# A change to a kernel

A Trainium2 kernel in Tile for eight cores. Each change is traced through the code before it is run; then its result is given, and at the end why.

## The inputs

From the reference program:

~~~python
kernel_name = 'mk_xattn_seq_d1_seqx_r2_ee4a18'
~~~

The reference program's inputs, by name, type and shape, before any split over the cores:

~~~text
x: bfloat16 [32, 512, 512]
ctx_1024: bfloat16 [32, 77, 512]
L0_xattn_norm_w: bfloat16 [512]
L0_xattn_Wq: bfloat16 [512, 512]
L0_xattn_Wkv: bfloat16 [1024, 512]
L0_xattn_Wo: bfloat16 [512, 512]
~~~

## The kernel

This version passes the check below.

~~~python
import numpy as np
import concourse.bass as bass
import concourse.tile as tile
from concourse import mybir
from concourse.libnrt import (
    PhysicalAddress,
    get_dma_mask_from_physical,
    logical_to_physical_core_id,
)
BF = mybir.dt.bfloat16
F32 = mybir.dt.float32
ALU = mybir.AluOpType
ACT = mybir.ActivationFunctionType
ET = mybir.EngineType
NB = 4
T = 512
D = 512
S = 77
H = 16
HD = 32
G = 4
SCALE = 1.0 / float(np.sqrt(HD))
EPS = 1e-6
def input_shard_spec():
    return {}
def _tables():
    half = HD // 2
    inv = 1.0 / 10000.0 ** (np.arange(half, dtype=np.float64) / half)
    freq = np.concatenate([inv, inv])
    fr = np.tile(freq, 4)
    c = np.arange(T)
    t = 4 * (c % 128) + c // 128
    ang = fr[:, None] * t[None, :]
    kk = np.arange(S)
    angk = fr[:, None] * kk[None, :]
    R = np.zeros((HD, HD))
    for d in range(half):
        R[d, d + half] = -1.0
        R[d + half, d] = 1.0
    Rb = np.kron(np.eye(4), R)
    cols = [
        np.eye(128),
        Rb.T,
        Rb,
        np.ones((128, 32)),
        np.cos(angk),
        np.sin(angk),
        np.cos(ang),
        np.sin(ang),
    ]
    return np.concatenate(cols, axis=1).astype(np.float32)
def kernel(tc: tile.TileContext, ins: dict, outs: list) -> None:
    nc = tc.nc
    x, ctx = ins["x"], ins["ctx_1024"]
    nw, wq, wkv, wo = (ins["L0_xattn_" + n] for n in ("norm_w", "Wq", "Wkv", "Wo"))
    out = outs[0]
    import ml_dtypes
    tab_np = _tables().astype(ml_dtypes.bfloat16)
    tab_d = nc.inline_tensor(tab_np, name="rope_tables")
    NT = tab_np.shape[1]
    pid = nc.sync.partition_id()
    from contextlib import ExitStack
    with ExitStack() as st:
        const = st.enter_context(tc.sbuf_pool(name="const", bufs=1))
        setup_cm = tc.sbuf_pool(name="setup", bufs=2)
        work = setup_cm.__enter__()
        ps_s = st.enter_context(tc.psum_pool(name="ps_s", bufs=1))
        ps = st.enter_context(tc.psum_pool(name="ps", bufs=4))
        recv = const.tile([128, 7, NB, 4 * D], BF, name="recv")
        tab = const.tile([128, NT], BF, name="tab")
        ident = tab[:, 0:128]
        RbT = tab[:, 128:256]
        Rb = tab[:, 256:384]
        ones = tab[:, 384:416]
        cosk = tab[:, 416 : 416 + S]
        sink = tab[:, 416 + S : 416 + 2 * S]
        o = 416 + 2 * S
        cosq = tab[:, o : o + T]
        sinq = tab[:, o + T : o + 2 * T]
        nc.scalar.preload_act_table_set("natural_log_exp_and_others")
        x_sb = const.tile([128, NB, 4, D], BF, name="x_sb")
        ctx_sb = work.tile([S, NB, D], BF, name="ctx_sb", bufs=1)
        nw_sb = const.tile([128, 4], BF, name="nw_sb")
        nc.scalar.dma_start(out=tab[:], in_=tab_d[:, :])
        nc.sync.dma_start(
            out=ctx_sb[:],
            in_=ctx[bass.ds(pid * NB, NB)].rearrange("b s d -> s b d"),
        )
        for b in range(NB):
            nc.sync.dma_start(
                out=x_sb[:, b],
                in_=x[bass.ds(pid * NB + b, 1)].rearrange("o (p j) d -> p (o j) d", j=4),
            )
        with nc.allow_non_contiguous_dma(reason="512 norm weights"):
            nc.scalar.dma_start(out=nw_sb[:], in_=nw.rearrange("(k p) -> p k", p=128))
        nwf = const.tile([128, 4], F32, name="nwf")
        nc.vector.tensor_copy(out=nwf[:], in_=nw_sb[:])
        wT = {}
        for nm, src in (("k", wkv[0:D, :]), ("q", wq), ("v", wkv[D : 2 * D, :]), ("o", wo)):
            raw = work.tile([128, 4, D], BF, name="wraw")
            nc.scalar.dma_start(out=raw[:], in_=src.rearrange("(n p) d -> p n d", p=128))
            w = const.tile([128, 4, D], BF, name="w" + nm)
            wT[nm] = w
            for k in range(4):
                pt = ps.tile([128, D], BF, name="mm")
                for n in range(4):
                    nc.tensor.transpose(pt[:, n * 128 : (n + 1) * 128], raw[:, n, k * 128 : (k + 1) * 128], ident)
                if nm == "q":
                    nc.vector.tensor_scalar(out=w[:, k, :], in0=pt[:], scalar1=nwf[:, k : k + 1], scalar2=None, op0=ALU.mult)
                elif k % 2:
                    nc.vector.tensor_copy(out=w[:, k, :], in_=pt[:])
                else:
                    nc.scalar.copy(out=w[:, k, :], in_=pt[:])
        ctxT = const.tile([128, 4, NB, S], BF, name="ctxT")
        for b in range(NB):
            pt = ps.tile([128, 4, 128], BF, name="mm")
            for k in range(4):
                nc.tensor.transpose(pt[:, k, 0:S], ctx_sb[:, b, k * 128 : (k + 1) * 128], ident[0:S, 0:S])
            nc.vector.tensor_copy(out=ctxT[:, :, b, :], in_=pt[:, :, 0:S])
        K1 = const.tile([128, G, NB, S], BF, name="K1")
        K2 = const.tile([128, G, NB, S], BF, name="K2")
        cb = cosk.unsqueeze(1).to_broadcast([128, NB, S])
        sb_ = sink.unsqueeze(1).to_broadcast([128, NB, S])
        for g in range(G):
            pk = ps.tile([128, NB, S], F32, name="mm")
            for k in range(4):
                nc.tensor.matmul(pk[:], lhsT=wT["k"][:, k, g * 128 : (g + 1) * 128], rhs=ctxT[:, k], start=k == 0, stop=k == 3)
            kb = work.tile([128, NB, S], BF, name="kb")
            nc.scalar.copy(out=kb[:], in_=pk[:])
            pr = ps.tile([128, NB, S], F32, name="mm")
            nc.tensor.matmul(pr[:], lhsT=RbT, rhs=kb[:], start=True, stop=True)
            t1 = work.tile([128, NB, S], BF, name="t1")
            t2 = work.tile([128, NB, S], BF, name="t2")
            nc.vector.tensor_tensor(out=t1[:], in0=kb[:], in1=cb, op=ALU.mult)
            nc.vector.tensor_tensor(out=t2[:], in0=pr[:], in1=sb_, op=ALU.mult)
            nc.vector.tensor_tensor(out=K1[:, g], in0=t1[:], in1=t2[:], op=ALU.add)
            p2 = ps.tile([128, NB, S], F32, name="mm")
            nc.tensor.matmul(p2[:], lhsT=Rb, rhs=K1[:, g], start=True, stop=True)
            nc.scalar.copy(out=K2[:, g], in_=p2[:])
        V = const.tile([S, NB, D], BF, name="V")
        for b in range(NB):
            pv = ps.tile([S, D], F32, name="mm")
            for k in range(4):
                nc.tensor.matmul(pv[:], lhsT=ctxT[:, k, b, :], rhs=wT["v"][:, k, :], start=k == 0, stop=k == 3)
            nc.vector.tensor_copy(out=V[:, b, :], in_=pv[:])
        ss = const.tile([128, NB, 4], F32, name="ss")
        rr = const.tile([128, NB, 4], F32, name="rr")
        mhalf = const.tile([128, 4], F32, name="mhalf")
        nc.gpsimd.memset(mhalf[:], -0.5)
        for b in range(NB):
            for j in range(4):
                junk = work.tile([128, D], BF, name="junk")
                nc.scalar.activation(out=junk[:], in_=x_sb[:, b, j, :], func=ACT.Square, accum_out=ss[:, b, j : j + 1])
            nc.gpsimd.tensor_scalar(out=rr[:, b, :], in0=ss[:, b, :], scalar1=1.0 / D, scalar2=EPS, op0=ALU.mult, op1=ALU.add)
            nc.gpsimd.tensor_tensor(out=rr[:, b, :], in0=rr[:, b, :], in1=mhalf[:], op=ALU.pow)
        setup_cm.__exit__(None, None, None)
        work = st.enter_context(tc.sbuf_pool(name="work", bufs=2, reuse_waits="tile"))
        with tc.collective(replica_groups=[list(range(8))], shared_outs=[recv[:]], sems=NB) as cc:
            for b in range(NB):
                xT = work.tile([128, 4, T], BF, name="xT")
                for j in range(4):
                    xn = work.tile([128, D], BF, name="xn")
                    nc.vector.tensor_scalar(out=xn[:], in0=x_sb[:, b, j, :], scalar1=rr[:, b, j : j + 1], scalar2=None, op0=ALU.mult)
                    pt = ps.tile([128, 4, 128], BF, name="mm")
                    for k in range(4):
                        nc.tensor.transpose(pt[:, k, :], xn[:, k * 128 : (k + 1) * 128], ident)
                    nc.vector.tensor_copy(out=xT[:, :, j * 128 : (j + 1) * 128], in_=pt[:])
                oT = work.tile([128, G, T], BF, name="oT")
                for g in range(G):
                    pq = ps.tile([128, T], F32, name="mm")
                    for k in range(4):
                        nc.tensor.matmul(pq[:], lhsT=wT["q"][:, k, g * 128 : (g + 1) * 128], rhs=xT[:, k, :], start=k == 0, stop=k == 3)
                    qb = work.tile([128, T], BF, name="qb")
                    nc.vector.tensor_copy(out=qb[:], in_=pq[:])
                    A = work.tile([128, T], BF, name="A")
                    B = work.tile([128, T], BF, name="B")
                    nc.vector.tensor_tensor(out=A[:], in0=qb[:], in1=cosq, op=ALU.mult)
                    nc.gpsimd.tensor_tensor(out=B[:], in0=qb[:], in1=sinq, op=ALU.mult)
                    sc = ps_s.tile([S, 4, T], F32, name="sc")
                    for h in range(4):
                        r = slice(32 * h, 32 * h + 32)
                        nc.tensor.matmul(sc[:, h, :], lhsT=K1[r, g, b, :], rhs=A[r, :], start=True, stop=False)
                    for h in range(4):
                        r = slice(32 * h, 32 * h + 32)
                        nc.tensor.matmul(sc[:, h, :], lhsT=K2[r, g, b, :], rhs=B[r, :], start=False, stop=True)
                    P = work.tile([S, 4, T], BF, name="P")
                    nc.scalar.activation(out=P[:], in_=sc[:], func=ACT.Exp, scale=SCALE)
                    den = ps.tile([128, T], F32, name="mm")
                    num = ps.tile([128, T], F32, name="mm")
                    for h in range(4):
                        r = slice(32 * h, 32 * h + 32)
                        nc.tensor.matmul(den[r, :], lhsT=ones[0:S, :], rhs=P[:, h, :], start=True, stop=True, tile_position=(0, 32 * h))
                    for h in range(4):
                        r = slice(32 * h, 32 * h + 32)
                        c0 = g * 128 + 32 * h
                        nc.tensor.matmul(num[r, :], lhsT=V[:, b, c0 : c0 + 32], rhs=P[:, h, :], start=True, stop=True, tile_position=(0, 32 * h))
                    lnd = work.tile([128, T], F32, name="lnd")
                    nc.scalar.activation(out=lnd[:], in_=den[:], func=ACT.Ln)
                    rden = work.tile([128, T], BF, name="rden")
                    nc.scalar.activation(out=rden[:], in_=lnd[:], func=ACT.Exp, scale=-1.0)
                    nc.vector.tensor_tensor(out=oT[:, g, :], in0=num[:], in1=rden[:], op=ALU.mult)
                y = work.tile([128, 4, D], BF, name="y")
                for j in range(4):
                    po = ps.tile([128, D], F32, name="mm")
                    for g in range(G):
                        nc.tensor.matmul(po[:], lhsT=oT[:, g, j * 128 : (j + 1) * 128], rhs=wT["o"][:, g, :], start=g == 0, stop=g == 3)
                    nc.vector.tensor_tensor(out=y[:, j, :], in0=po[:], in1=x_sb[:, b, j, :], op=ALU.add)
                for arm in tc.SwitchCoreId([ET.Pool, ET.SP], n=128):
                    rank = arm.logical % 8
                    base = arm.logical - rank
                    if rank:
                        dst = logical_to_physical_core_id(base, arm.node_id_4)
                        pa = PhysicalAddress.from_phys(dst, node_id=arm.node_id_4)
                        cc.remote_dma(
                            recv[:, rank - 1, b, :],
                            y[:].rearrange("p j d -> p (j d)"),
                            remote_sem=cc.sems[b],
                            pid=pa.pnc,
                            routing_id=pa.rid,
                            dma_engine_mask=get_dma_mask_from_physical(int(arm), dst),
                        )
                    else:
                        if b == 0:
                            cc.wait_entry_barrier(synchronizes=[recv[:]])
                        nc.sync.dma_start(
                            out=out[b].rearrange("(p j) d -> p (j d)", j=4),
                            in_=y[:].rearrange("p j d -> p (j d)"),
                        )
                        inc = 0
                        for r in range(1, 8):
                            src = logical_to_physical_core_id(base + r, arm.node_id_4)
                            inc += bin(get_dma_mask_from_physical(src, int(arm))).count("1")
                        cc.wait_inc(cc.sems[b], inc, acquire=[recv[:, :, b, :]])
                        for r in range(1, 8):
                            nc.sync.dma_start(
                                out=out[r * NB + b].rearrange("(p j) d -> p (j d)", j=4),
                                in_=recv[:, r - 1, b, :],
                            )
~~~

## The check

Each version is built for the chip and then run in the instruction-level simulator with its race detector on. The run must end, and the outputs must be finite and agree with the reference within bounds. A version can fail by a data race, a semaphore race, a deadlock, NaN or inf, wrong values, a read of memory that it has not written, or a refusal by the build. The simulator fills memory that was never written with NaN and refuses most reads of bytes that still belong to an earlier tile. Tile gives a tile its slot at its first write; tiles of one tag take their slots in the order in which the code first writes them, while other ready work may be reordered; a deadlock over slots is found when the kernel is built.

## Change 1, to the kernel above

~~~diff
--- before.py
+++ after.py
@@ -62,177 +62,289 @@
     from contextlib import ExitStack
     with ExitStack() as st:
         const = st.enter_context(tc.sbuf_pool(name="const", bufs=1))
-        setup_cm = tc.sbuf_pool(name="setup", bufs=2)
-        work = setup_cm.__enter__()
+        work = st.enter_context(tc.sbuf_pool(name="work", bufs=2))
         ps_s = st.enter_context(tc.psum_pool(name="ps_s", bufs=1))
-        ps = st.enter_context(tc.psum_pool(name="ps", bufs=4))
+        ps = st.enter_context(tc.psum_pool(name="ps", bufs=1))
         recv = const.tile([128, 7, NB, 4 * D], BF, name="recv")
         tab = const.tile([128, NT], BF, name="tab")
         ident = tab[:, 0:128]
         RbT = tab[:, 128:256]
-        Rb = tab[:, 256:384]
         ones = tab[:, 384:416]
         cosk = tab[:, 416 : 416 + S]
         sink = tab[:, 416 + S : 416 + 2 * S]
         o = 416 + 2 * S
         cosq = tab[:, o : o + T]
         sinq = tab[:, o + T : o + 2 * T]
-        nc.scalar.preload_act_table_set("natural_log_exp_and_others")
         x_sb = const.tile([128, NB, 4, D], BF, name="x_sb")
-        ctx_sb = work.tile([S, NB, D], BF, name="ctx_sb", bufs=1)
+        ctx_sb = work.tile([S, NB, D], BF, name="P")
         nw_sb = const.tile([128, 4], BF, name="nw_sb")
+        nwf = const.tile([128, 4], F32, name="nwf")
+        ss = const.tile([128, NB, 4], F32, name="ss")
+        rr = const.tile([128, NB, 4], F32, name="rr")
+        mhalf = const.tile([128, 4], F32, name="mhalf")
+        ctxT = const.tile([128, 4, NB, S], BF, name="ctxT")
+        K1 = const.tile([128, G, NB, S], BF, name="K1")
+        K2 = const.tile([128, G, NB, S], BF, name="K2")
+        V = const.tile([S, NB, D], BF, name="V")
+        wT = {n: const.tile([128, 4, D], BF, name="w" + n) for n in "kqvo"}
+        raw = {}
+        for nm, tag in (("k", "y"), ("q", "y"), ("v", "oT"), ("o", "oT")):
+            raw[nm] = work.tile([128, 4, D], BF, name=tag)
+        wsrc = {"k": wkv[0:D, :], "q": wq, "v": wkv[D : 2 * D, :], "o": wo}
+        def load_w(eng, nm):
+            eng.dma_start(out=raw[nm][:], in_=wsrc[nm].rearrange("(n p) d -> p n d", p=128))
+        def load_x(b):
+            nc.sync.dma_start(
+                out=x_sb[:, b],
+                in_=x[bass.ds(pid * NB + b, 1)].rearrange("o (p j) d -> p (o j) d", j=4),
+            )
         nc.scalar.dma_start(out=tab[:], in_=tab_d[:, :])
+        load_w(nc.scalar, "k")
+        load_w(nc.scalar, "q")
+        with nc.allow_non_contiguous_dma(reason="512 norm weights"):
+            nc.gpsimd.dma_start(out=nw_sb[:], in_=nw.rearrange("(k p) -> p k", p=128))
         nc.sync.dma_start(
             out=ctx_sb[:],
             in_=ctx[bass.ds(pid * NB, NB)].rearrange("b s d -> s b d"),
         )
-        for b in range(NB):
-            nc.sync.dma_start(
-                out=x_sb[:, b],
-                in_=x[bass.ds(pid * NB + b, 1)].rearrange("o (p j) d -> p (o j) d", j=4),
-            )
-        with nc.allow_non_contiguous_dma(reason="512 norm weights"):
-            nc.scalar.dma_start(out=nw_sb[:], in_=nw.rearrange("(k p) -> p k", p=128))
-        nwf = const.tile([128, 4], F32, name="nwf")
-        nc.vector.tensor_copy(out=nwf[:], in_=nw_sb[:])
-        wT = {}
-        for nm, src in (("k", wkv[0:D, :]), ("q", wq), ("v", wkv[D : 2 * D, :]), ("o", wo)):
-            raw = work.tile([128, 4, D], BF, name="wraw")
-            nc.scalar.dma_start(out=raw[:], in_=src.rearrange("(n p) d -> p n d", p=128))
-            w = const.tile([128, 4, D], BF, name="w" + nm)
-            wT[nm] = w
-            for k in range(4):
-                pt = ps.tile([128, D], BF, name="mm")
-                for n in range(4):
-                    nc.tensor.transpose(pt[:, n * 128 : (n + 1) * 128], raw[:, n, k * 128 : (k + 1) * 128], ident)
-                if nm == "q":
-                    nc.vector.tensor_scalar(out=w[:, k, :], in0=pt[:], scalar1=nwf[:, k : k + 1], scalar2=None, op0=ALU.mult)
-                elif k % 2:
-                    nc.vector.tensor_copy(out=w[:, k, :], in_=pt[:])
-                else:
-                    nc.scalar.copy(out=w[:, k, :], in_=pt[:])
-        ctxT = const.tile([128, 4, NB, S], BF, name="ctxT")
-        for b in range(NB):
-            pt = ps.tile([128, 4, 128], BF, name="mm")
-            for k in range(4):
-                nc.tensor.transpose(pt[:, k, 0:S], ctx_sb[:, b, k * 128 : (k + 1) * 128], ident[0:S, 0:S])
-            nc.vector.tensor_copy(out=ctxT[:, :, b, :], in_=pt[:, :, 0:S])
-        K1 = const.tile([128, G, NB, S], BF, name="K1")
-        K2 = const.tile([128, G, NB, S], BF, name="K2")
+        load_x(0)
+        load_w(nc.sync, "v")
+        load_w(nc.sync, "o")
+        for b in range(1, NB):
+            load_x(b)
         cb = cosk.unsqueeze(1).to_broadcast([128, NB, S])
         sb_ = sink.unsqueeze(1).to_broadcast([128, NB, S])
-        for g in range(G):
-            pk = ps.tile([128, NB, S], F32, name="mm")
+        rot = ["m0", "m1", "m2", "m3"]
+        cnt = [0]
+        lim = [4]
+        def bank(shape, dt):
+            t = ps.tile(shape, dt, name=rot[cnt[0] % lim[0]])
+            cnt[0] += 1
+            return t
+        def copy(eng, o_, i_):
+            if eng is nc.scalar:
+                eng.copy(out=o_, in_=i_)
+            else:
+                eng.tensor_copy(out=o_, in_=i_)
+        def w_trans(nm, k, eng):
+            pt = bank([128, D], BF)
+            for n in range(4):
+                nc.tensor.transpose(pt[:, n * 128 : (n + 1) * 128], raw[nm][:, n, k * 128 : (k + 1) * 128], ident)
+            if nm == "q":
+                if eng is nc.scalar:
+                    nc.scalar.activation(out=wT[nm][:, k, :], in_=pt[:], func=ACT.Copy, scale=nwf[:, k : k + 1])
+                else:
+                    nc.vector.tensor_scalar(out=wT[nm][:, k, :], in0=pt[:], scalar1=nwf[:, k : k + 1], scalar2=None, op0=ALU.mult)
+            else:
+                copy(eng, wT[nm][:, k, :], pt[:])
+        def ctx_trans(b, eng):
+            pt = bank([128, 4, 128], BF)
+            for k in range(4):
+                nc.tensor.transpose(pt[:, k, 0:S], ctx_sb[:, b, k * 128 : (k + 1) * 128], ident[0:S, 0:S])
+            copy(eng, ctxT[:, :, b, :], pt[:, :, 0:S])
+        def keys(g):
+            pk = bank([128, NB, S], F32)
             for k in range(4):
                 nc.tensor.matmul(pk[:], lhsT=wT["k"][:, k, g * 128 : (g + 1) * 128], rhs=ctxT[:, k], start=k == 0, stop=k == 3)
             kb = work.tile([128, NB, S], BF, name="kb")
             nc.scalar.copy(out=kb[:], in_=pk[:])
-            pr = ps.tile([128, NB, S], F32, name="mm")
+            pr = bank([128, NB, S], F32)
             nc.tensor.matmul(pr[:], lhsT=RbT, rhs=kb[:], start=True, stop=True)
+            rb = work.tile([128, NB, S], BF, name="rb")
+            nc.scalar.copy(out=rb[:], in_=pr[:])
             t1 = work.tile([128, NB, S], BF, name="t1")
             t2 = work.tile([128, NB, S], BF, name="t2")
-            nc.vector.tensor_tensor(out=t1[:], in0=kb[:], in1=cb, op=ALU.mult)
-            nc.vector.tensor_tensor(out=t2[:], in0=pr[:], in1=sb_, op=ALU.mult)
-            nc.vector.tensor_tensor(out=K1[:, g], in0=t1[:], in1=t2[:], op=ALU.add)
-            p2 = ps.tile([128, NB, S], F32, name="mm")
-            nc.tensor.matmul(p2[:], lhsT=Rb, rhs=K1[:, g], start=True, stop=True)
-            nc.scalar.copy(out=K2[:, g], in_=p2[:])
-        V = const.tile([S, NB, D], BF, name="V")
-        for b in range(NB):
-            pv = ps.tile([S, D], F32, name="mm")
+            mul, add, sub = ALU.mult, ALU.add, ALU.subtract
+            nc.vector.tensor_tensor(out=K1[:, g], in0=kb[:], in1=cb, op=mul)
+            nc.vector.tensor_tensor(out=t1[:], in0=rb[:], in1=sb_, op=mul)
+            nc.vector.tensor_tensor(out=K1[:, g], in0=K1[:, g], in1=t1[:], op=add)
+            nc.vector.tensor_tensor(out=K2[:, g], in0=kb[:], in1=sb_, op=mul)
+            nc.vector.tensor_tensor(out=t2[:], in0=rb[:], in1=cb, op=mul)
+            nc.vector.tensor_tensor(out=K2[:, g], in0=K2[:, g], in1=t2[:], op=sub)
+        def values(b, eng):
+            pv = bank([S, D], F32)
             for k in range(4):
                 nc.tensor.matmul(pv[:], lhsT=ctxT[:, k, b, :], rhs=wT["v"][:, k, :], start=k == 0, stop=k == 3)
-            nc.vector.tensor_copy(out=V[:, b, :], in_=pv[:])
-        ss = const.tile([128, NB, 4], F32, name="ss")
-        rr = const.tile([128, NB, 4], F32, name="rr")
-        mhalf = const.tile([128, 4], F32, name="mhalf")
-        nc.gpsimd.memset(mhalf[:], -0.5)
-        for b in range(NB):
-            for j in range(4):
-                junk = work.tile([128, D], BF, name="junk")
-                nc.scalar.activation(out=junk[:], in_=x_sb[:, b, j, :], func=ACT.Square, accum_out=ss[:, b, j : j + 1])
+            copy(eng, V[:, b, :], pv[:])
+        def square(b, j, eng):
+            if eng is nc.scalar:
+                junk = work.tile([128, D], BF, name="junkA", bufs=1)
+                eng.activation(out=junk[:], in_=x_sb[:, b, j, :], func=ACT.Square, accum_out=ss[:, b, j : j + 1])
+            else:
+                junk = work.tile([128, D], BF, name="junkV", bufs=1)
+                eng.scalar_tensor_tensor(out=junk[:], in0=x_sb[:, b, j, :], scalar=1.0, in1=x_sb[:, b, j, :], op0=ALU.mult, op1=ALU.mult, accum_out=ss[:, b, j : j + 1])
+        def rstat(b):
             nc.gpsimd.tensor_scalar(out=rr[:, b, :], in0=ss[:, b, :], scalar1=1.0 / D, scalar2=EPS, op0=ALU.mult, op1=ALU.add)
             nc.gpsimd.tensor_tensor(out=rr[:, b, :], in0=rr[:, b, :], in1=mhalf[:], op=ALU.pow)
-        setup_cm.__exit__(None, None, None)
-        work = st.enter_context(tc.sbuf_pool(name="work", bufs=2, reuse_waits="tile"))
-        with tc.collective(replica_groups=[list(range(8))], shared_outs=[recv[:]], sems=NB) as cc:
+        xT = {}
+        oT = {}
+        y = {}
+        AB = {}
+        SC = {}
+        PP = {}
+        DN = {}
+        RD = {}
+        def x_norm(b, j):
+            xn = work.tile([128, D], BF, name="xn")
+            nc.vector.tensor_scalar(out=xn[:], in0=x_sb[:, b, j, :], scalar1=rr[:, b, j : j + 1], scalar2=None, op0=ALU.mult)
+            return xn
+        def x_trans(b, j, eng):
+            if j == 0:
+                xT[b] = work.tile([128, 4, T], BF, name="xT")
+            xn = x_norm(b, j)
+            pt = bank([128, 4, 128], BF)
+            for k in range(4):
+                nc.tensor.transpose(pt[:, k, :], xn[:, k * 128 : (k + 1) * 128], ident)
+            copy(eng, xT[b][:, :, j * 128 : (j + 1) * 128], pt[:])
+        def q_proj(u):
+            b, g = divmod(u, G)
+            pq = bank([128, T], F32)
+            for k in range(4):
+                nc.tensor.matmul(pq[:], lhsT=wT["q"][:, k, g * 128 : (g + 1) * 128], rhs=xT[b][:, k, :], start=k == 0, stop=k == 3)
+            A = work.tile([128, T], BF, name="A")
+            B = work.tile([128, T], BF, name="B")
+            nc.vector.tensor_tensor(out=A[:], in0=pq[:], in1=cosq, op=ALU.mult)
+            nc.vector.tensor_tensor(out=B[:], in0=pq[:], in1=sinq, op=ALU.mult)
+            AB[u] = (A, B)
+        def scores(u):
+            b, g = divmod(u, G)
+            sc = ps_s.tile([S, 4, T], F32, name="sc")
+            for Kx, Q, first in ((K1, AB[u][0], True), (K2, AB[u][1], False)):
+                for h in range(4):
+                    r = slice(32 * h, 32 * h + 32)
+                    nc.tensor.matmul(sc[:, h, :], lhsT=Kx[r, g, b, :], rhs=Q[r, :], start=first, stop=not first)
+            P = work.tile([S, 4, T], BF, name="P")
+            nc.scalar.activation(out=P[:], in_=sc[:], func=ACT.Exp, scale=SCALE)
+            PP[u] = P
+        def dennum(u):
+            b, g = divmod(u, G)
+            P = PP.pop(u)
+            den = ps.tile([128, T], F32, name="m2")
+            num = ps.tile([128, T], F32, name="m3")
+            for h in range(4):
+                r = slice(32 * h, 32 * h + 32)
+                nc.tensor.matmul(den[r, :], lhsT=ones[0:S, :], rhs=P[:, h, :], start=True, stop=True, tile_position=(0, 32 * h))
+            for h in range(4):
+                r = slice(32 * h, 32 * h + 32)
+                c0 = g * 128 + 32 * h
+                nc.tensor.matmul(num[r, :], lhsT=V[:, b, c0 : c0 + 32], rhs=P[:, h, :], start=True, stop=True, tile_position=(0, 32 * h))
+            nc.scalar.activation(out=den[:], in_=den[:], func=ACT.Ln)
+            rden = work.tile([128, T], BF, name="rden")
+            nc.scalar.activation(out=rden[:], in_=den[:], func=ACT.Exp, scale=-1.0)
+            RD[u] = (num, rden)
+        def o_mult(u):
+            b, g = divmod(u, G)
+            if g == 0:
+                oT[b] = work.tile([128, G, T], BF, name="oT")
+            num, rden = RD.pop(u)
+            nc.vector.tensor_tensor(out=oT[b][:, g, :], in0=num[:], in1=rden[:], op=ALU.mult)
+        def w_out(b, j):
+            if j == 0:
+                y[b] = work.tile([128, 4, D], BF, name="y")
+            po = bank([128, D], F32)
+            for g in range(G):
+                nc.tensor.matmul(po[:], lhsT=oT[b][:, g, j * 128 : (j + 1) * 128], rhs=wT["o"][:, g, :], start=g == 0, stop=g == 3)
+            nc.vector.tensor_tensor(out=y[b][:, j, :], in0=po[:], in1=x_sb[:, b, j, :], op=ALU.add)
+        def ship(cc, b, p):
+            j0 = p * JP
+            f = slice(j0 * D, (j0 + JP) * D)
+            sem = cc.sems[b * (4 // JP) + p]
+            def dst_rows(bb):
+                return out[bb].rearrange("(p j) d -> p j d", j=4)[:, j0 : j0 + JP, :]
+            for arm in tc.SwitchCoreId([ET.Pool, ET.SP], n=128):
+                rank = arm.logical % 8
+                base = arm.logical - rank
+                if rank:
+                    dst = logical_to_physical_core_id(base, arm.node_id_4)
+                    pa = PhysicalAddress.from_phys(dst, node_id=arm.node_id_4)
+                    cc.remote_dma(
+                        recv[:, rank - 1, b, f],
+                        y[b][:, j0 : j0 + JP].rearrange("p j d -> p (j d)"),
+                        remote_sem=sem,
+                        pid=pa.pnc,
+                        routing_id=pa.rid,
+                        dma_engine_mask=get_dma_mask_from_physical(int(arm), dst),
+                    )
+                else:
+                    if b == 0 and p == 0:
+                        cc.wait_entry_barrier(synchronizes=[recv[:]])
+                    nc.sync.dma_start(out=dst_rows(b), in_=y[b][:, j0 : j0 + JP])
+                    inc = 0
+                    for r in range(1, 8):
+                        src = logical_to_physical_core_id(base + r, arm.node_id_4)
+                        inc += bin(get_dma_mask_from_physical(src, int(arm))).count("1")
+                    cc.wait_inc(sem, inc, acquire=[recv[:, :, b, f]])
+                    for r in range(1, 8):
+                        nc.sync.dma_start(
+                            out=dst_rows(r * NB + b),
+                            in_=recv[:, r - 1, b, f].rearrange("p (j d) -> p j d", j=JP),
+                        )
+        JP = 2
+        with tc.collective(replica_groups=[list(range(8))], shared_outs=[recv[:]], sems=NB * (4 // JP)) as cc, \
+                tc.manual_schedule(engines={ET.PE, ET.Activation, ET.DVE, ET.Pool}):
+            va, ac = nc.vector, nc.scalar
+            nc.gpsimd.memset(mhalf[:], -0.5)
+            nc.scalar.preload_act_table_set("natural_log_exp_and_others")
+            nc.vector.tensor_copy(out=nwf[:], in_=nw_sb[:])
+            for k in range(4):
+                w_trans("k", k, (va, ac)[k % 2])
             for b in range(NB):
-                xT = work.tile([128, 4, T], BF, name="xT")
+                ctx_trans(b, (va, ac)[b % 2])
+            for j in range(4):
+                square(0, j, (va, ac)[j % 2])
+            rstat(0)
+            keys(0)
+            for k in range(4):
+                w_trans("q", k, (va, ac)[k % 2])
+            for j in range(4):
+                x_trans(0, j, (va, ac)[j % 2])
+            q_proj(0)
+            lim[0] = 2
+            filler = {
+                0: [lambda k=k: w_trans("v", k, (va, ac)[k % 2]) for k in range(4)] + [lambda: keys(1), lambda: values(0, va)],
+                1: [lambda: keys(2)] + [lambda j=j: square(1, j, va) for j in range(2)],
+                2: [lambda: keys(3)] + [lambda j=j: square(1, j, va) for j in range(2, 4)] + [lambda: rstat(1)],
+                3: [lambda k=k: w_trans("o", k, (va, ac)[k % 2]) for k in range(4)] + [lambda: values(1, va)],
+                6: [lambda: values(2, va)],
+                10: [lambda: values(3, va)],
+            }
+            NU = NB * G
+            sq = {4: 2, 5: 2, 8: 3, 9: 3}
+            xs = {}
+            for b in range(1, NB):
                 for j in range(4):
-                    xn = work.tile([128, D], BF, name="xn")
-                    nc.vector.tensor_scalar(out=xn[:], in0=x_sb[:, b, j, :], scalar1=rr[:, b, j : j + 1], scalar2=None, op0=ALU.mult)
-                    pt = ps.tile([128, 4, 128], BF, name="mm")
-                    for k in range(4):
-                        nc.tensor.transpose(pt[:, k, :], xn[:, k * 128 : (k + 1) * 128], ident)
-                    nc.vector.tensor_copy(out=xT[:, :, j * 128 : (j + 1) * 128], in_=pt[:])
-                oT = work.tile([128, G, T], BF, name="oT")
-                for g in range(G):
-                    pq = ps.tile([128, T], F32, name="mm")
-                    for k in range(4):
-                        nc.tensor.matmul(pq[:], lhsT=wT["q"][:, k, g * 128 : (g + 1) * 128], rhs=xT[:, k, :], start=k == 0, stop=k == 3)
-                    qb = work.tile([128, T], BF, name="qb")
-                    nc.vector.tensor_copy(out=qb[:], in_=pq[:])
-                    A = work.tile([128, T], BF, name="A")
-                    B = work.tile([128, T], BF, name="B")
-                    nc.vector.tensor_tensor(out=A[:], in0=qb[:], in1=cosq, op=ALU.mult)
-                    nc.gpsimd.tensor_tensor(out=B[:], in0=qb[:], in1=sinq, op=ALU.mult)
-                    sc = ps_s.tile([S, 4, T], F32, name="sc")
-                    for h in range(4):
-                        r = slice(32 * h, 32 * h + 32)
-                        nc.tensor.matmul(sc[:, h, :], lhsT=K1[r, g, b, :], rhs=A[r, :], start=True, stop=False)
-                    for h in range(4):
-                        r = slice(32 * h, 32 * h + 32)
-                        nc.tensor.matmul(sc[:, h, :], lhsT=K2[r, g, b, :], rhs=B[r, :], start=False, stop=True)
-                    P = work.tile([S, 4, T], BF, name="P")
-                    nc.scalar.activation(out=P[:], in_=sc[:], func=ACT.Exp, scale=SCALE)
-                    den = ps.tile([128, T], F32, name="mm")
-                    num = ps.tile([128, T], F32, name="mm")
-                    for h in range(4):
-                        r = slice(32 * h, 32 * h + 32)
-                        nc.tensor.matmul(den[r, :], lhsT=ones[0:S, :], rhs=P[:, h, :], start=True, stop=True, tile_position=(0, 32 * h))
-                    for h in range(4):
-                        r = slice(32 * h, 32 * h + 32)
-                        c0 = g * 128 + 32 * h
-                        nc.tensor.matmul(num[r, :], lhsT=V[:, b, c0 : c0 + 32], rhs=P[:, h, :], start=True, stop=True, tile_position=(0, 32 * h))
-                    lnd = work.tile([128, T], F32, name="lnd")
-                    nc.scalar.activation(out=lnd[:], in_=den[:], func=ACT.Ln)
-                    rden = work.tile([128, T], BF, name="rden")
-                    nc.scalar.activation(out=rden[:], in_=lnd[:], func=ACT.Exp, scale=-1.0)
-                    nc.vector.tensor_tensor(out=oT[:, g, :], in0=num[:], in1=rden[:], op=ALU.mult)
-                y = work.tile([128, 4, D], BF, name="y")
-                for j in range(4):
-                    po = ps.tile([128, D], F32, name="mm")
-                    for g in range(G):
-                        nc.tensor.matmul(po[:], lhsT=oT[:, g, j * 128 : (j + 1) * 128], rhs=wT["o"][:, g, :], start=g == 0, stop=g == 3)
-                    nc.vector.tensor_tensor(out=y[:, j, :], in0=po[:], in1=x_sb[:, b, j, :], op=ALU.add)
-                for arm in tc.SwitchCoreId([ET.Pool, ET.SP], n=128):
-                    rank = arm.logical % 8
-                    base = arm.logical - rank
-                    if rank:
-                        dst = logical_to_physical_core_id(base, arm.node_id_4)
-                        pa = PhysicalAddress.from_phys(dst, node_id=arm.node_id_4)
-                        cc.remote_dma(
-                            recv[:, rank - 1, b, :],
-                            y[:].rearrange("p j d -> p (j d)"),
-                            remote_sem=cc.sems[b],
-                            pid=pa.pnc,
-                            routing_id=pa.rid,
-                            dma_engine_mask=get_dma_mask_from_physical(int(arm), dst),
-                        )
-                    else:
-                        if b == 0:
-                            cc.wait_entry_barrier(synchronizes=[recv[:]])
-                        nc.sync.dma_start(
-                            out=out[b].rearrange("(p j) d -> p (j d)", j=4),
-                            in_=y[:].rearrange("p j d -> p (j d)"),
-                        )
-                        inc = 0
-                        for r in range(1, 8):
-                            src = logical_to_physical_core_id(base + r, arm.node_id_4)
-                            inc += bin(get_dma_mask_from_physical(src, int(arm))).count("1")
-                        cc.wait_inc(cc.sems[b], inc, acquire=[recv[:, :, b, :]])
-                        for r in range(1, 8):
-                            nc.sync.dma_start(
-                                out=out[r * NB + b].rearrange("(p j) d -> p (j d)", j=4),
-                                in_=recv[:, r - 1, b, :],
-                            )
+                    xs.setdefault(max(4 * (b - 1) - 1 + j, 0) if b > 1 else (2 if j < 2 else 3), []).append((b, j))
+            for s in range(NU + 5):
+                if s >= 2 and s - 2 < NU:
+                    o_mult(s - 2)
+                if s < NU:
+                    scores(s)
+                for b, j in xs.get(s, []):
+                    if s != 2 and s != 3 or b != 1:
+                        x_trans(b, j, va)
+                pre = [f for f in filler.get(s, [])]
+                if s in (0, 1, 2):
+                    for f in pre:
+                        f()
+                    pre = []
+                for b, j in xs.get(s, []):
+                    if b == 1:
+                        x_trans(b, j, va)
+                if s + 1 < NU:
+                    q_proj(s + 1)
+                if 1 <= s <= NU:
+                    dennum(s - 1)
+                for f in pre:
+                    f()
+                if s in sq:
+                    h = 0 if s % 4 == 0 else 2
+                    square(sq[s], h, ac)
+                    square(sq[s], h + 1, ac)
+                    if h:
+                        rstat(sq[s])
+                wj = s - 5
+                if 0 <= wj < 4 * NB:
+                    b, j = divmod(wj, 4)
+                    w_out(b, j)
+                    if j % JP == JP - 1:
+                        ship(cc, b, j // JP)
~~~

### Trace

1. The hunk's parts in order.
 - Pools: `work` is one pool with bufs 2, `ps` has bufs 1 with tags `m0`..`m3`, and `sc` keeps its four banks.
 - Loads: `ctx_sb` takes tag `P`, raw k and q take tag `y`, and raw v and o take tag `oT`; `nw` moves to the gpsimd queue.
 - Helpers: `w_trans`, `ctx_trans`, `keys` (K2 formed on DVE, `Rb` gone), `values`, `square`, `rstat`, `x_trans`, `q_proj`, `scores`, `dennum` (Ln in place in PSUM), `o_mult`, `w_out`.
 - `ship` sends half a batch on one of 8 semaphores.
 - `manual_schedule` covers PE, Activation, DVE and Pool, and a software pipeline runs over `s` with tables `filler`, `sq`, `xs`.

2. PSUM. `sc` is [77, 4, 512] fp32, or 8 KiB per partition, which is four banks. Tags `m0`..`m3` are one bank each. The total is eight of eight, so it fits. After `lim[0] = 2`, `bank` uses only `m0` and `m1`, leaving `m2` and `m3` to `den` and `num`.

3. SBUF, in bytes per partition with 32-byte rounding.
 - const: recv 114688, tab 3200, x_sb 16384, small tiles 224, ctxT with K1 and K2 7392, V 4096, weights 16384. The sum is 162368.
 - work: P, y, oT and xT at 8192 each give 32768. kb, rb, t1 and t2 give 5120, the two junk tiles 2048, xn 2048, A and B 4096, rden 2048. The sum is 48128.
 - The total is 210496 against about 208 KiB. The Trainium skill's SBUF page gives about 208 KiB usable on trn2. It fits by about 2,300 bytes.

4. Can the shared tags lock up under a fixed order?
 - `P`: P(0) takes the second slot. P(1) needs `ctx_sb` finished, and `ctx_trans` runs in the prelude. P(2) at s=2 needs `dennum(0)`, issued at s=1.
 - `oT`: `oT[0]` is first written by `o_mult(0)` at s=2 and needs raw v, whose transposes are in `filler[0]`. `oT[1]` at s=6 needs raw o, transposed at s=3. `oT[2]` at s=10 needs `w_out(0,3)`, at s=8.
 - `y`: `y[0]` at s=5 follows raw k, and `y[1]` at s=9 follows raw q. `y[2]` at s=13 follows the ships of batch 0 at s=6 and s=8.
 - `xT`: `xT[2]` at s=3 needs the last use of `xT[0]`, `q_proj(3)`, issued at s=2. `xT[3]` at s=7 needs `q_proj(7)`, issued at s=6.
 Each release is written before the claim that needs it, so no slot cycle appears.

5. `den` and `num` with one slot each: at s=2, `o_mult(0)` reads num(0) and is written before `dennum(1)`. A middle trip at s=9 runs `o_mult(7)` and then `dennum(8)`. The last trip at s=16 runs `o_mult(14)` and then `dennum(15)`. The order serves the slots.

6. Is the new K2 the same quantity? Before, `lhsT=Rb` gave R^T K1 with K1 = k cos + Rk sin. Since R^T = -R and R^T R = I, this is k sin - Rk cos. The new lines form `kb*sin` and subtract `rb*cos`. The values agree up to bf16 rounding.

7. Are K, V and the output weights there before use? `keys(1)` is in `filler[0]`, `keys(2)` in 1 and `keys(3)` in 2, each one trip before its `scores`. `values(0)` at s=0 precedes `dennum(0)` at s=1, and `values(1)` at s=3 precedes `dennum(4)` at s=5. `values(2)` at s=6 precedes s=9, and `values(3)` at s=10 precedes s=13. `w_trans("o")` at s=3 precedes `w_out(0,0)` at s=5. These are all in time.

8. Is `rr` there before each `x_trans`? `x_norm` reads `rr[:, b, j : j + 1]`, and only `rstat(b)` writes `rr[:, b, :]`.
 - b=0: four `square(0, j)` calls and `rstat(0)` stand in the prelude before `x_trans(0, j)`.
 - b=1: squares run in `filler[1]` and `filler[2]`, and `rstat(1)` ends `filler[2]`. At s=2 the `pre` list runs before the second `xs` loop, which holds `x_trans(1,0)` and `x_trans(1,1)`.
 - b=2: the key is `max(4 * (b - 1) - 1 + j, 0)` = 3 + j, so trips 3, 4, 5 and 6. But `sq = {4: 2, 5: 2, 8: 3, 9: 3}` places `square(2, 0)` and `square(2, 1)` at the end of s=4, and `square(2, 2)`, `square(2, 3)` and `rstat(2)` at the end of s=5.

9. Trip s=3 by hand: `xs[3]` is [(1,2), (1,3), (2,0)]. In the first loop the test `s != 2 and s != 3 or b != 1` is false for b=1 and true for (2,0), so `x_trans(2, 0, va)` is issued. It reads `rr[:, 2, 0:1]`. No earlier instruction writes those bytes: so far only `rstat(0)` and `rstat(1)` have run. Could a later `rstat(2)` be moved ahead? The dependency taken from code order is a write after a read, and DVE and Pool are under `manual_schedule`, so `rstat(2)` comes after. Trips 4 and 5 repeat the read for j=1 and j=2; at s=5 `x_trans(2, 2)` still stands above the `sq` block. Only j=3 at s=6 finds `rr` written.

10. Batch 3 has the same shape: its keys are 7, 8, 9 and 10, while `rstat(3)` comes at the end of s=9. Columns j=0..2 read `rr[:, 3, :]` unwritten.

11. Does any earlier write cover these bytes? `rr` is a const tile with its own slot, no memset touches it, and the `mhalf` memset is another tile. The bytes are never-written memory, which the simulator holds as NaN. If the read were let through, the NaN would then pass through `xn`, `xT`, A and B into the scores of batch 2.

12. Remaining places, briefly. `ship` indexes `b * 2 + p`, 0..7, matching `sems=NB * (4 // JP)`. The wait acquires the same `f` columns the senders write, and the increment is per send as before. `scalar_tensor_tensor` has both inputs in the same quadrant. DVE reads only one PSUM operand in `q_proj` and `o_mult`.

13. Weighing: space, slots, K2 and semaphores close. The certain fault, on every schedule, is the read of `rr[:, 2, 0:1]` at s=3 ahead of `rstat(2)` at s=5. Its face is a read of unwritten memory; NaN is the nearest alternative label. The forecast is a failure by reading memory that was never written.

Verdict before the run: it reads memory that it has not written, or goes out of bounds (chance of passing: 3 in 100).

### Result

The version read memory that it had not written, or went out of bounds.

~~~text
concourse.bass_interp.WorkerFailure: Worker process crashed during simulation: 1 (exit code 1), 2 (exit code 1), 3 (exit code 1), 4 (exit code 1), 5 (exit code 1), 6 (exit code 1), 7 (exit code 1), 8 (exit code 1)
Worker 1 raised RuntimeError: Attempt to read data for sbuf tensor rr_115 (id: 13) accessed memory that's uninitialized
(The other workers' errors are in this exception's `raised`, and on stderr.)
~~~

## Trying a fix

Steps 8 to 10 found it: all eight workers refuse the read of `rr_115`, the const tile `rr`, because `x_trans(2, 0)` stands before `rstat(2)`. Batch 3 repeats the slip. Each `rstat` must precede its batch's first `x_norm`; retiming `sq` keeps the transpose pipeline.

~~~diff
--- before.py
+++ after.py
@@ -310,5 +310,5 @@
             }
             NU = NB * G
-            sq = {4: 2, 5: 2, 8: 3, 9: 3}
+            sq = {1: 2, 2: 2, 5: 3, 6: 3}
             xs = {}
             for b in range(1, NB):
@@ -338,5 +338,5 @@
                     f()
                 if s in sq:
-                    h = 0 if s % 4 == 0 else 2
+                    h = 0 if s % 4 == 1 else 2
                     square(sq[s], h, ac)
                     square(sq[s], h + 1, ac)
~~~

Batch 2 now gets columns 0 and 1 at s=1, 2 and 3 plus `rstat(2)` at s=2, before s=3. Batch 3 finishes at s=6, before s=7. All four columns of `ss` are still written, and no tile is added. ACT may wait for x loads that were issued earlier, without a cycle. The remaining risk is a fault in the half-batch sends or the numerics that this read hid. Chance of passing: 86 in 100.

The patched version passed the check.

The run confirms the patch, which was not run on a chip. It cures the fault in both batches, adds no wait beyond the data's own, and gives up only the later placement of the ACT squares: those of batch 2 now share trips 1 and 2 with `keys`, and those of batch 3 stand in trips 5 and 6. The two edited lines were tested only together. "all eight workers refuse the read" says too much: eight exited with code 1, and only Worker 1's error is printed.

## Why change 1 failed

The deciding rule is Tile's: dependencies follow the written order, so a statistic written after its reader is ordered behind the read and cannot supply it. Before the change, the setup loop wrote all four batches of `rr` before the first `xn` was formed, which protected every column.

A chip would be harmed too (not run): the code scales three row groups of batches 2 and 3 by whatever SBUF held.

The trace in hindsight. Step 9 decided it, by setting `xs[3]`, which contains (2,0), against the `rstat(2)` at the end of trip 5, and by noting that the later write could not move ahead of the read. Recounted, steps 8 to 10 hold, and so does the space sum: 162368 + 48128 = 210496. In the patched version `rstat(2)` ends trip 2 and `rstat(3)` ends trip 6, each one trip before the first `x_trans` of its batch. The pass also settles that the slots, the half-batch sends and the new K2 hold in the simulator. The failing run showed a refused read of `rr`, not a NaN reaching an output.

To carry over. When a hand-ordered pipeline places producers and consumers through separate trip tables, list for each batch the trip and the position within it of the statistic's write and of its first read.
